# A change to a kernel

A Trainium2 kernel in raw Bass for eight cores. Each change is traced through the code before it is run; then its result is given, and at the end why.

## The inputs

From the reference program:

~~~python
kernel_name = 'mk_seq_preln_d4_jaxref_r8_8fc7a2'
~~~

The reference program's inputs, by name, type and shape, before any split over the cores:

~~~text
L0_attn_x: float32 [4, 512, 128]
L0_attn_g1: float32 [128]
L0_attn_b1: float32 [128]
L0_attn_Wqkv_a: float32 [128, 384]
L0_attn_bqkv_a: float32 [384]
L0_attn_Wp_a: float32 [128, 128]
L0_attn_bp_a: float32 [128]
L0_attn_Wqkv_s: float32 [128, 384]
L0_attn_bqkv_s: float32 [384]
L0_attn_Wo_s: float32 [128, 128]
L0_attn_bo_s: float32 [128]
L0_attn_Wo: float32 [128, 128]
L0_attn_bo: float32 [128]
L0_attn_gm: float32 [128]
L0_attn_bm: float32 [128]
L0_attn_W1: float32 [128, 512]
L0_attn_b1m: float32 [512]
L0_attn_W2: float32 [512, 128]
L0_attn_b2m: float32 [128]
L0_ffn_gate_w: float32 [8, 128]
L0_ffn_experts_gate_up: float32 [8, 352, 128]
L0_ffn_experts_down: float32 [8, 128, 176]
L0_ffn_shared_gate_w: float32 [352, 128]
L0_ffn_shared_up_w: float32 [352, 128]
L0_ffn_shared_down_w: float32 [128, 352]
L0_ffn_shared_expert_gate_w: float32 [1, 128]
L1_attn_ln_g: float32 [128]
L1_attn_ln_b: float32 [128]
L1_attn_qkv_w: float32 [384, 128]
L1_attn_qkv_b: float32 [384]
L1_attn_gate_w: float32 [128, 128]
L1_attn_gate_b: float32 [128]
L1_attn_proj_w: float32 [128, 128]
L1_attn_proj_b: float32 [128]
L1_ffn_gate_w: float32 [16, 128]
L1_ffn_gate_bias: float32 [16]
L1_ffn_Wg: float32 [16, 64, 128]
L1_ffn_Wu: float32 [16, 64, 128]
L1_ffn_Wd: float32 [16, 128, 64]
L1_ffn_Ws_g: float32 [128, 128]
L1_ffn_Ws_u: float32 [128, 128]
L1_ffn_Ws_d: float32 [128, 128]
L2_attn_ln_w: float32 [128]
L2_attn_ln_b: float32 [128]
L2_attn_Wi: float32 [64, 128]
L2_attn_bi: float32 [64]
L2_attn_Wf: float32 [64, 128]
L2_attn_bf: float32 [64]
L2_attn_Wz: float32 [64, 128]
L2_attn_bz: float32 [64]
L2_attn_Wo: float32 [64, 128]
L2_attn_bo: float32 [64]
L2_attn_Wp: float32 [128, 64]
L2_attn_bp: float32 [128]
L2_ffn_W_fc: float32 [512, 128]
L2_ffn_W_proj: float32 [128, 512]
L3_attn_wq: float32 [128, 128]
L3_attn_bq: float32 [128]
L3_attn_wk: float32 [128, 128]
L3_attn_bk: float32 [128]
L3_attn_wv: float32 [128, 128]
L3_attn_bv: float32 [128]
L3_attn_wo: float32 [128, 128]
L3_attn_bo: float32 [128]
L3_ffn_router_w: float32 [128, 8]
L3_ffn_router_b: float32 [8]
L3_ffn_w1: float32 [8, 128, 512]
L3_ffn_b1: float32 [8, 512]
L3_ffn_gate: float32 [8, 512]
L3_ffn_w2: float32 [8, 512, 128]
L3_ffn_b2: float32 [8, 128]
L3_ffn_sw1: float32 [128, 256]
L3_ffn_sb1: float32 [256]
L3_ffn_sgate: float32 [256]
L3_ffn_sw2: float32 [256, 128]
L3_ffn_sb2: float32 [128]
L3_ffn_shared_weight: float32 []
L3_ffn_ln_g: float32 [128]
L3_ffn_ln_b: float32 [128]
~~~

## The kernel

This version passes the check below. Parts that the changes do not touch are left out, as marked.

~~~python
from contextlib import ExitStack
import numpy as np
import concourse.bass as bass
from concourse import mybir
F32 = mybir.dt.float32
BF16 = mybir.dt.bfloat16
ALU = mybir.AluOpType
ACT = mybir.ActivationFunctionType
AX = mybir.AxisListType
P = 128
B, L, D, H = 4, 512, 128, 16
CORES = 8
CORES_PER_SEQ = CORES // B
E = D // H
NT = L // P
HALVES = 2
TPH = NT // HALVES
HALF = L // HALVES
OWN = L // CORES_PER_SEQ
OWN_TILES = OWN // P
VW = 32
GROUPS = H // 4
SCALE = float(E) ** -0.5
# ... lines 24 to 30 left out
def stacked_rows(g):
    first = 64 * (g // 4) + g % 4
    return slice(first, first + 4 * E, 4)
MOE = {"L0": dict(blocks=14, experts=8, table=9, topk=2),
# ... lines 35 to 86 left out
    nothing = np.full((P, P), NEG)
# ... lines 88 to 102 left out
def lay_out(x):
# ... lines 104 to 185 left out
    down = padded(np.concatenate([g["L0_ffn_experts_down"].transpose(1, 0, 2).reshape(D, -1),
# ... lines 187 to 190 left out
    down = np.concatenate([g["L1_ffn_Wd"].transpose(1, 0, 2).reshape(D, -1), g["L1_ffn_Ws_d"]], 1)
# ... lines 192 to 208 left out
    for core in range(CORES):
# ... lines 210 to 222 left out
def program(nc, T, at, shapes):
    with ExitStack() as ctx:
# ... lines 225 to 232 left out
        def S(name):
            if name in ONCE:
                return ONCE[name]
            if name not in phase["sems"]:
                phase["sems"][name] = phase["open"].enter_context(nc.semaphore(name.replace(".", "_")))
            return phase["sems"][name]
# ... lines 239 to 241 left out
        def end_phase(last=False):
# ... lines 243 to 250 left out
        PS = ctx.enter_context(nc.psum_tensor("PS", [P, 8, 512], F32))
        X = sb("X", [P, NT, D])
# ... lines 253 to 256 left out
        AT = sb("AT", [P, L])
        XS, OUT, QN = A2[:, 0:OWN_TILES, :], A2[:, OWN_TILES:, :], AT[:, 0:OWN]
        NTT = sb("NTT", [P, L])
        T0 = sb("T0", [P, L])
# ... lines 261 to 272 left out
        PR = sb("PR", [P, 8, 512])
# ... lines 274 to 278 left out
        N_INTO, N_DOWN = ({n: shapes[kind + n][1] for n in MOE} for kind in ("in", "down"))
        EARLY = sb("EARLY", [P, N_INTO["L0"] + N_DOWN["L0"]])
        assert N_DOWN["L3"] <= N_INTO["L0"] + N_DOWN["L0"]
        INTO = {"L0": EARLY[:, 0:N_INTO["L0"]], "L1": sb("into_L1", [P, N_INTO["L1"]]),
                "L3": sb("into_L3", [P, N_INTO["L3"]])}
        DOWN = {"L0": EARLY[:, N_INTO["L0"]:], "L1": sb("down_L1", [P, N_DOWN["L1"]]), "L3": EARLY[:, 0:N_DOWN["L3"]]}
# ... lines 285 to 316 left out
        def cf(name, a=0, b=None):
            o, n, r = at["cf"][name]
            return CF[:, o + a:o + (n if b is None else b)]
# ... lines 320 to 322 left out
        def row(name):
            o, n, r = at["rows"][name]
            return ROWS[0:1, o:o + n]
        def row_by(name, n):
            return row(name).unsqueeze(1).to_broadcast([1, n, P])
        def half(h):
            return slice(HALF * h, HALF * (h + 1))
        def tile(t):
            return slice(P * t, P * (t + 1))
        def bank(i):
            return PS[:, i, :]
        def hbank(i):
            return PS[:, i, 0:HALF]
# ... lines 336 to 359 left out
        def half_tiles(nt, hf):
            return range(nt // HALVES * hf, nt // HALVES * (hf + 1))
# ... lines 362 to 365 left out
        def vector_norm(v, k, link, before=None):
            src, nt, _ = NORMS[k]
            for hf in range(HALVES):
# ... lines 369 to 376 left out
                ts = slice(nt // HALVES * hf, nt // HALVES * (hf + 1))
# ... lines 378 to 383 left out
            for pos, which in enumerate(RSTDS[k]):
                dst = A2 if which == "second" else tok(T1) if k == "n0m" else A
                rstd = 5 if which == "second" else 1
                for hf in range(HALVES):
                    v.wait_ge(S("norm_rstd"), RSTD_AT[k] + len(RSTDS[k]) * hf + pos + 1)
                    for t in half_tiles(nt, hf):
                        v.tensor_scalar(dst[:, t, :], src[:, t, :], moments[:, t, 0:1], small[:, rstd, t:t + 1],
                                        ALU.subtract, ALU.mult).then_inc(S(k + "_" + which), 1)
        def gpsimd_norm(g, k):
            nt, n = NORMS[k][1], len(RSTDS[k])
            for hf in range(HALVES):
                ts = slice(nt // HALVES * hf, nt // HALVES * (hf + 1))
                g.wait_ge(S("norm_var"), RSTD_AT[k] + n * (hf + 1))
                if n == 1:
                    var, factor = (0, 1) if RSTDS[k] == ("first",) else (4, 5)
                    i = g.tensor_tensor(small[:, factor, ts], small[:, var, ts], small[:, 7, ts], ALU.pow)
                else:
# ... lines 401 to 408 stand in the diff
                pe.matmul(bank(b), cb("ident"), cb("mask_k"), start=True, stop=True, skip_group_check=True)
        def tensor_norm(pe, k, between=None):
            _, nt, results = NORMS[k]
            if k in WARM:
                keep_warm(pe, k, 3 if k == "n3" else 6)
            if between:
                between()
            for s, (src, _, affine) in enumerate(results):
                for hf in range(HALVES):
                    pe.wait_ge(S(k + ("_second" if src is A2 else "_first")), nt // HALVES * (hf + 1))
# ... lines 419 to 424 stand in the diff
            _, nt, results = NORMS[k]
            for s, (_, dst, affine) in enumerate(results):
                for hf in range(HALVES):
# ... lines 428 to 432 left out
                    else:
                        i = act.activation(dst[:, cols], turned, ACT.Identity, bias=affine[1], scale=affine[0])
# ... lines 435 to 444 left out
        def tensor_values(pe, a, hf):
            if a == "s":
                pe.wait_ge(S("a.v_in"), hf + 1)
            pe.matmul(hbank(4 + hf), row("ones"), row_by(a + "_bv", TPH), start=True, stop=True,
                      skip_group_check=True)
# ... lines 450 to 453 left out
        def tensor_qkv(pe, a):
# ... lines 455 to 462 left out
            if a == "l":
                for hf in range(HALVES):
                    wait_norm(pe, "n1", hf + 1)
# ... lines 466 to 478 left out
                    last = pe.matmul(PS[:, 6 + hf, t:t + 1], T2[:, tile(TPH * hf + t)], cf("ones"),
                                     start=(t == 0), stop=True, skip_group_check=True)
# ... lines 481 to 515 left out
        def scalar_qk(act, a):
# ... lines 517 to 522 left out
            def made(hf):
                for i in makes(a, hf):
                    n = count(a, hf, i)
                    dst, e, src = (T0, T1)[i][:, half(hf)], (T2, T3)[i][:, half(hf)], hbank(2 * i + hf)
                    bias = w(lay, a + ("_bq", "_bk")[i])
# ... lines 528 to 536 left out
            def made_s(i):
                act.wait_ge(S("a.p2"), both("a", 1))
                act.wait_ge(S("s.qk"), i + 1)
                if i == 0:
                    act.wait_ge(S("s.bias"), 1)
                bias, scale = (vec[:, 2:3], SCALE) if i == 0 else (w(lay, "s_bk"), 1.0)
# ... lines 543 to 554 left out
            elif a == "s":
                for i in range(2):
                    made_s(i)
            else:
# ... lines 559 to 565 stand in the diff
            return QM[:, TPH * hf:TPH * (hf + 1), j, :]
        def only(j):
            return cf("one_of_four", j, j + 1)
        def second_parts(act, a, hf):
# ... lines 570 to 585 left out
        def gpsimd_parts(g, chain, step):
# ... lines 587 to 594 left out
            else:
                hf, first = divmod(2 * (step - 4), 4)
# ... lines 597 to 602 left out
        def vector_qk(v, a, link):
            lay = LAYER[a]
            if a == "s":
                v.tensor_scalar(vec[:, 2:3], w("L0", "s_bq"), SCALE, None, ALU.mult).then_inc(S("s.bias"), 1)
# ... lines 607 to 611 left out
            def gated(hf):
                hs, ts = half(hf), slice(TPH * hf, TPH * (hf + 1))
                v.wait_ge(S("l.gate_mean"), hf + 1)
                link(v.tensor_scalar(GM[:, ts], PS[:, 6 + hf, 0:TPH], EPS, None, ALU.add))
                v.reciprocal(GM[:, ts], GM[:, ts]).then_inc(S("l.gate_inverse"), 1)
                v.wait_ge(S("l.gate_row"), hf + 1)
                link(v.tensor_tensor(T3[:, hs], hbank(6 + hf), T2[:, hs], ALU.mult))
                for i, (dst, bias) in enumerate(((T0, "_bq"), (T1, "_bk"))):
                    v.wait_ge(S("l.qk"), count(a, hf, i))
                    v.scalar_tensor_tensor(out=dst[:, hs], in0=hbank(2 * i + hf), scalar=w(lay, a + bias),
                                           in1=T3[:, hs], op0=ALU.add, op1=ALU.mult).then_inc(S("l.z"), 1)
# ... lines 623 to 652 left out
        def stack(eng, a, by, stages=range(4)):
            if a == "a" and by != "ACT":
                eng.wait_ge(S("zero_a"), 2)
            for stage, g in ISSUED[a][by]:
                if stage not in stages:
                    continue
                hf, part = STAGES[a][stage]
                c, heads = half(hf), slice(HPH * part, HPH * (part + 1))
                of = slice(HPH * E * part, HPH * E * (part + 1))
                q, k = Q_PARTS[g], K_PARTS[g]
                for n in sorted({q, k} if a != "f" or hf else {k}):
                    eng.wait_ge(S(a + f".p{n}"), both(a, hf))
                to = QK[a][stacked_rows(g), heads, :, c]
                parts = all_parts(a)[of, q:3 + k + 1:3 + k - q, c]
                if a == "f" and hf == 0:
                    to, parts = KS[a][stacked_rows(g), heads, c], parts_of(a, 1, k)[of, c]
                eng.dma_start(to, parts).then_inc(S(a + f".stacked{hf}{part}_{by}"), 16)
# ... lines 670 to 675 left out
        STEPS, UNITS = 8, 4
# ... lines 677 to 679 left out
        LEAD, TURN = {"a": 10, "f": 11}, {"a": 3, "f": 2}
# ... lines 681 to 686 left out
        def score_1(pe, a, n):
            step, u = divmod(n, UNITS)
            t, first = place(a, step)
# ... lines 690 to 692 left out
            if a == "a":
                lo = 1 if t == 0 else 0
                for j in range(2):
                    h = first + 2 * u + j
                    last = pe.matmul(PS[:, b, 256 * j + 128 * lo:256 * (j + 1)], QS[a][:, h, tile(t)],
                                     KS[a][:, h, P * (t - 1 + lo):P * (t + 1)], start=True, stop=True,
                                     skip_group_check=True)
# ... lines 700 to 749 left out
        def sync_max(sp, a, which=range(STEPS)):
            for step in which:
                t, first = place(a, step)
                sp.wait_ge(S(a + ".m_rows"), step + 1)
                sp.dma_start(QS[a][M_ROW:M_ROW + 3, first:first + HEADS[a], query_tile(a, t)], MR[0:3 * HEADS[a], :]
                             ).then_inc(S(a + ".m_in"), 16)
        def score_2(pe, a, n):
            step, u = divmod(n, UNITS)
            t, first = place(a, step)
# ... lines 759 to 763 left out
            if a == "a":
                pe.matmul(bank(b), cb("ident"), cb("mask_k0" if t == 0 else "mask_k"), start=True, stop=True,
                          skip_group_check=True)
# ... lines 767 to 804 left out
        def copy_out(act, a, o):
# ... lines 806 to 811 left out
            else:
                t, first = place(a, o)
                i = act.activation(BIG[:, first // 4, tile(t)], PS[:, 5 + o % 2, 0:P], ACT.Copy)
            i.then_inc(S(a + ".out"), 1)
        def steps(a):
            for s in range(-LEAD[a], ALL_UNITS):
                one = s + LEAD[a]
                turn = one // UNITS - 1 if one % UNITS == TURN[a] and one >= UNITS and one // UNITS <= STEPS else None
                if a == "a" and one // UNITS == 1:
                    turn = 0 if one == UNITS else None
                yield s, (one if one < ALL_UNITS else None), turn
        def tensor_softmax(pe, a):
# ... lines 824 to 827 left out
            keep_warm(pe, a + ".s1", 3)
            if a == "f":
                pe.wait_ge(S("m_zero"), 1)
            for s, one, turn in steps(a):
                if s == 0:
                    pe.wait_ge(S(a + ".v_in"), HALVES)
                    if a == "a":
# ... lines 835 to 846 stand in the diff
                    tensor_values(pe, "s", 0)
                if turn is not None and (a == "f" or turn):
                    turn_max(pe, a, turn)
# ... lines 850 to 859 left out
            values(pe, a, ALL_UNITS // PER[a] - 1)
        def scalar_softmax(act, a):
            every = 4 * PER[a]
# ... lines 863 to 868 stand in the diff
                        copy_out(act, a, s // every - 1)
            copy_out(act, a, ALL_UNITS // every - 1)
        def vector_softmax(v, a, link):
# ... lines 872 to 879 left out
        def k_turned(a, hf):
            first = HALF * hf if a == "s" else 0
# ... lines 882 to 895 left out
                last = pe.transpose(k_turned(a, hf)[:, tile(t)], T1[:, tile(TPH * hf + t)], cf("ident"))
# ... lines 897 to 930 left out
        def tensor_linear(pe, a):
# ... lines 932 to 957 left out
            for n in range(NT):
                if a == "s" and n == 1:
                    pe.wait_ge(S("a.ot"), 3)
# ... lines 961 to 967 left out
                    for i in range(GROUPS * (n + 1), GROUPS * (n + 2)):
                        tensor_linear_products(pe, a, i)
                if n == 0 and a == "l":
# ... lines 971 to 976 stand in the diff
            pe.matmul(PS[:, 6, half(hf)], w("L0", "Wp_a"), OT[:, half(hf)], start=True, stop=True
                      ).then_inc(S("a.proj"), 1)
        def vector_k_turned(v, a, hf):
            v.wait_ge(S(a + ".k_turned"), hf + 1)
            v.tensor_copy(T2[:, half(hf)], k_turned(a, hf)).then_inc(S(a + ".k_in"), 1)
        def vector_linear(v, a, link):
            mask = cf("causal").unsqueeze(1).to_broadcast([P, 4, P])
# ... lines 984 to 1038 left out
        GATHERS = {"a": ((0, 1, 0, 2), (7, 5, 2, 1), (3, 3, 3, 1)),
# ... lines 1040 to 1044 left out
        def gather_columns(a, step):
            first, n = GATHERS[a][step][2:]
# ... lines 1047 to 1053 left out
        def tensor_gather(pe, a, step):
            first, n = GATHERS[a][step][2:]
# ... lines 1056 to 1082 left out
        def tensor_bias(pe, bias, hf, nt=NT):
            per = nt // HALVES
            pe.matmul(PS[:, 4 + hf, 0:P * per], row("ones"), row_by(bias, per), start=True, stop=True,
                      skip_group_check=True)
        def tensor_back(pe, name, bias, lhs, rhs, depth=1, ready=None, nt=NT, late=(), early=False):
# ... lines 1088 to 1092 left out
            for hf in range(HALVES):
# ... lines 1094 to 1097 left out
                for t in range(per):
                    for k in range(depth):
                        last = pe.matmul(PS[:, 4 + hf, tile(t)], lhs(k, per * hf + t), rhs(k),
                                         start=(not bias and t == 0 and k == 0), stop=True,
                                         skip_group_check=True)
                last.then_inc(S(name), 1)
        def vector_back(v, name, dst, other, link, hf, nt=NT):
            per = nt // HALVES
            v.wait_ge(S(name), hf + 1)
            ts = slice(per * hf, per * (hf + 1))
# ... lines 1108 to 1110 left out
        TILES = {"L0": NT, "L1": NT, "L3": OWN_TILES}
        Y_BANK = 6
        def gate_block(m, b):
            return INTO[m][:, 2 * P * b:2 * P * b + P]
        def up_block(m, b):
            return INTO[m][:, 2 * P * b + P:2 * P * (b + 1)]
# ... lines 1117 to 1127 left out
        def turn_weights(pe, m, b):
            pe.wait_ge(S(m + ".cp"), 1)
            out = bank(b).bitcast(BF16)
            for t in range(TILES[m]):
                last = pe.transpose(out[0:3 * MOE[m]["table"], tile(t)], parts_by_tile(m)[:, t, :], cb("ident"))
            last.then_inc(S(m + ".ct_turned"), 1)
        def copy_weights(act, m, b):
            t3, n = 3 * MOE[m]["table"], P * TILES[m]
            act.wait_ge(S(m + ".ct_turned"), 1)
            act.activation(CT[0:t3, 0:n], bank(b).bitcast(BF16)[0:t3, 0:n], ACT.Copy).then_inc(S(m + ".ct_in"), 1)
# ... lines 1138 to 1145 stand in the diff
            return PR[:, 2 + b % 2, :]
        def GATED(b):
            home, i = divmod(b % GATED_SLOTS, 4)
            return (PR[:, 4 + i, :], BIG[:, i, :], QM[:, i, :, :].rearrange("p j q -> p (j q)"))[home]
        def tensor_experts(pe, m):
# ... lines 1151 to 1166 stand in the diff
                pe.matmul(weight_bank(m, b), HOT[m][:, tile(b)], CT[0:t3, :], start=True, stop=True
                          ).then_inc(S(m + ".weights"), 1)
# ... lines 1169 to 1191 stand in the diff
                if b >= 2:
                    act.wait_ge(S(m + ".gated"), b - 1)
                act.activation(SILU(b), bank(2 * (b % 2)), ACT.Silu).then_inc(S(m + ".silu"), 1)
            for b in range(AHEAD[m] - 1):
                silu(b)
            copy_weights(act, m, 4)
            for b in range(AHEAD[m] - 1, MOE[m]["blocks"]):
                silu(b)
            scalar_copy_y(act, m)
        def gated(v, m, b):
            v.wait_ge(S(m + ".silu"), b + 1)
            v.wait_ge(S(m + ".gate_up"), 2 * b + 2)
            if b >= GATED_SLOTS:
                v.wait_ge(S(m + ".hid"), b - GATED_SLOTS + 1)
            v.tensor_tensor(GATED(b), SILU(b), bank(2 * (b % 2) + 1), ALU.mult).then_inc(S(m + ".gated"), 1)
        def vector_experts(v, m):
            blocks = MOE[m]["blocks"]
            def hidden(b):
                v.wait_ge(S(m + ".gated"), b + 1)
                v.wait_ge(S(m + ".weights"), b + 1)
                if b >= 2:
# ... lines 1213 to 1221 stand in the diff
                    hidden(b)
# ... lines 1223 to 1244 stand in the diff
        FRONT = (0, 1, 2, 7)
        def tensor_experts_3(pe):
            t3, E1 = 3 * MOE["L3"]["table"], MOE["L3"]["table"]
            tensor_router(pe, "L3")
            pe.wait_ge(S("experts_L3"), 3 * 16)
            def products(p):
                if p == 3:
                    pe.wait_ge(S("L3.lg"), 1)
                elif p >= 4:
                    pe.wait_ge(S("L3.gelu"), 2 * (p - 3))
                for i in range(2):
                    last = pe.matmul(PS[:, FRONT[p % 4], OWN * i:OWN * (i + 1)], INTO["L3"][:, tile(2 * p + i)],
                                     AT[:, 0:OWN], start=True, stop=True, skip_group_check=True)
                last.then_inc(S("L3.front"), 1)
            def weights(e):
                if e >= 2:
                    pe.wait_ge(S("L3.hid"), PAIRS_PER_EXPERT * (e - 1))
                pe.matmul(PS[:, 3 + e % 2, 0:OWN], HOT["L3"][:, tile(e)], CT[0:t3, 0:OWN], start=True, stop=True
                          ).then_inc(S("L3.weights"), 1)
            def down(p):
                pe.wait_ge(S("L3.hid"), p + 1)
# ... lines 1266 to 1273 stand in the diff
            for t in range(OWN_TILES):
                last = pe.transpose(PS[0:E1, 5, tile(t)], CW[:, t, 0:E1], cf("ident"))
            last.then_inc(S("L3.c_turned"), 1)
            products(5)
            pe.wait_ge(S("L3.ct_in"), 1)
            weights(0)
            weights(1)
# ... lines 1281 to 1293 stand in the diff
            def gelu(p):
                if p >= 4:
                    act.wait_ge(S("L3.hid"), p - 3)
                act.wait_ge(S("L3.front"), p + 1)
                for i in range(2):
                    n = 2 * p + i
                    act.activation(PR[:, p % 4, OWN * i:OWN * (i + 1)], PS[:, FRONT[p % 4], OWN * i:OWN * (i + 1)],
                                   ACT.Gelu, bias=b1g[:, n:n + 1], scale=w("L3", "gate", n, n + 1)
# ... lines 1302 to 1306 left out
            act.activation(C32[0:E1, :], PS[0:E1, 5, 0:OWN], ACT.Copy).then_inc(S("L3.c_in"), 1)
# ... lines 1308 to 1310 left out
        def vector_experts_3(v):
            for p in range(PAIRS):
                e = p // PAIRS_PER_EXPERT
                v.wait_ge(S("L3.gelu"), 2 * (p + 1))
                v.wait_ge(S("L3.weights"), e + 1)
                if p >= 4:
                    v.wait_ge(S("L3.down"), p - 3)
                v.tensor_tensor(PR[:, 4 + p % 4, :].rearrange("p (i q) -> p i q", i=2),
                                PR[:, p % 4, :].rearrange("p (i q) -> p i q", i=2),
                                PS[:, 3 + e % 2, 0:OWN].unsqueeze(1).to_broadcast([P, 2, OWN]), ALU.mult
                                ).then_inc(S("L3.hid"), 1)
        def vector_last_norm(v):
            y = PS[:, 4:4 + OWN_TILES, 0:D]
            scaled = T1[:, 0:OWN].rearrange("p (t d) -> p t d", t=OWN_TILES)
            for t in range(OWN_TILES):
                v.wait_ge(S("L3.y_turned"), t + 1)
# ... lines 1327 to 1338 left out
        def rank_of(v, link, s, n, k, before, out, scratch, scratch2, halfway):
            G = s.shape[1]
# ... lines 1341 to 1343 left out
            bf = before.rearrange("p (i j) -> p i j", i=n).unsqueeze(1).to_broadcast(whole)
            s1 = scratch[:, 0:G * n * n].rearrange("p (g i j) -> p g i j", g=G, i=n)
# ... lines 1346 to 1396 left out
                link(v.tensor_tensor(sfc, sc, w("L1", "router1_b").unsqueeze(1).to_broadcast([P, nt, 16]), ALU.add))
# ... lines 1398 to 1460 left out
        def scalar_route(act, m):
            lg, sc, _, tmp = route_views(m)
            act.wait_ge(S(m + ".lg"), 1)
            act.activation(sc, tmp, ACT.Sigmoid if m == "L1" else ACT.Exp).then_inc(S(m + ".sg"), 1)
            if m == "L0":
                act.activation(small[:, 6, :], lg[:, :, 8], ACT.Exp, scale=-1.0).then_inc(S("L0.sw"), 1)
        def SPIKES(n):
            return PR[:, 6 + n % 2, :].bitcast(BF16)[:, HALF * (n // 2 % 2):HALF * (n // 2 % 2 + 1)]
        N = 64
        GATE_BANKS = (2, 3, 7, 0)
        LOG_IN, LOG_KEEP, IN_GATE, KEEP_GATE = (t[0:N, :] for t in (T0, T1, T2, T3))
        STABLE = big[0:N, 0:L + 1]
        Z_IN, Z_OUT = big[0:N, 2 * L:3 * L], big[0:N, 3 * L:4 * L]
        CELL, CELL_TANH = T0[0:N, :], T1[0:N, :]
        WALL_FIRST = at["L0"]["first"][0]
        CF_FIRST = at["cf"]["causal"][0]
        block = begin_phase()
        @block.sync
        def _(sp):
            sp.dma_start(flat(X), T["x"]).then_inc(S("x_in"), 16)
            sp.dma_start(WALL["L0"][:, 0:WALL_FIRST], T["wL0"][:, 0:WALL_FIRST]).then_inc(S("wall_L0_first"), 16)
            sp.dma_start(CB[:, :], T["cb"]).then_inc(S("cb_in"), 16)
            sp.dma_start(CF[:, CF_FIRST:], T["cf"][:, CF_FIRST:]).then_inc(S("cf_in"), 16)
            sp.dma_start(WALL["L0"][:, WALL_FIRST:], T["wL0"][:, WALL_FIRST:]).then_inc(S("wall_L0"), 16)
# ... lines 1485 to 1494 stand in the diff
            def bring_first(m):
                g.dma_start(INTO[m][:, :], T["in" + m]).then_inc(S("experts_" + m), 16)
                g.dma_start(HOT[m][:, :], T["hot" + m]).then_inc(S("experts_" + m), 16)
            def bring_down(m):
                g.dma_start(DOWN[m][:, :], T["down" + m]).then_inc(S("experts_" + m), 16)
# ... lines 1500 to 1510 left out
            g.wait_ge(S("a.m_in"), 16 * STEPS)
# ... lines 1512 to 1524 left out
            g.wait_ge(S("norm_rstd"), RSTD_AT["n1"])
# ... lines 1526 to 1530 left out
            g.wait_ge(S("L0.down"), MOE["L0"]["blocks"])
            bring_down("L3")
            g.wait_ge(S("norm_rstd"), RSTD_AT["n1f"])
# ... lines 1534 to 1541 left out
            g.wait_ge(S("L1.cp"), 1)
            g.tensor_tensor(flat(X), flat(X), flat(A), ALU.add).then_inc(S("x_plus_norm"), 1)
        @block.scalar
        def _(act):
            link = Link(act, S("scalar_chain"))
            act.dma_start(CF[:, 0:CF_FIRST], T["cf"][:, 0:CF_FIRST]).then_inc(S("ident_in"), 16)
# ... lines 1548 to 1551 left out
            act.activation(words("a", 1), small[:, 7, 0:1].unsqueeze(2).to_broadcast([P, H, HALF]), ACT.Copy, scale=0.0
                           ).then_inc(S("zero_a"), 1)
            act.wait_ge(S("wall_L0_first"), 16)
            scalar_norm(act, "n0")
# ... lines 1556 to 1561 stand in the diff
            scalar_norm(act, "n0m")
            for n in range(8):
                hf, m = divmod(n, 4)
                act.wait_ge(S("mlp.up"), n + 1)
                act.activation(BIG[:, m, half(hf)], hbank(m), ACT.Gelu, bias=w("L0", "b1m", m, m + 1)
                               ).then_inc(S("mlp.gelu"), 1)
            scalar_ready(link, ACT.Exp)
            scalar_norm(act, "n0f")
# ... lines 1570 to 1581 left out
        def _(v):
# ... lines 1583 to 1594 left out
            v.tensor_copy(T2[:, :], bank(K_TURNED["s"][0])).then_inc(S("s.k_in"), HALVES)
# ... lines 1596 to 1600 left out
                v.scalar_tensor_tensor(out=flat(A2)[:, half(hf)], in0=hbank((1, 7)[hf]), scalar=w("L0", "bo_s"),
                                       in1=flat(A2)[:, half(hf)], op0=ALU.add, op1=ALU.add
                                       ).then_inc(S("s.sum"), 1)
# ... lines 1604 to 1619 left out
        def _(pe):
# ... lines 1621 to 1625 left out
            def mlp_bias():
                pe.wait_ge(S("norm_stats"), TILES_AT["n0m"] + TPH + 1)
# ... lines 1628 to 1646 left out
            tensor_back(pe, "mixed", "bo", lambda k, t: flat(A2)[:, tile(t)], lambda k: w("L0", "Wo"),
                        ready=lambda hf: pe.wait_ge(S("s.sum"), hf + 1), early=True)
            tensor_norm(pe, "n0m", mlp_bias)
            for n in range(8):
                hf, m = divmod(n, 4)
                if n < 2:
                    wait_norm(pe, "n0m", n + 1)
# ... lines 1654 to 1657 left out
            tensor_back(pe, "mlp.back", "b2m", lambda k, t: BIG[:, k, tile(t)],
                        lambda k: w("L0", "W2", P * k, P * (k + 1)), depth=4,
                        ready=lambda hf: pe.wait_ge(S("mlp.gelu"), 4 * (hf + 1)), early=True)
            tensor_norm(pe, "n0f")
            tensor_experts(pe, "L0")
            tensor_norm(pe, "n1")
            tensor_qkv(pe, "l")
            tensor_linear_start(pe, "l")
            tensor_linear(pe, "l")
            tensor_back(pe, "l.back", "proj_b", lambda k, t: OT[:, tile(t)], lambda k: w("L1", "proj_w"),
# ... lines 1668 to 1673 stand in the diff
        @block.sync
        def _(sp):
            stack(sp, "f", "SP")
            sync_max(sp, "f")
            for t in range(OWN_TILES):
                sp.wait_ge(S("x_final"), t + 1)
                sp.dma_start(T["out"][:, tile(t)], OUT[:, t, :]).then_inc(S("out_done"), 16)
            sp.wait_ge(S("out_done"), 16 * OWN_TILES)
        @block.gpsimd
        def _(g):
# ... lines 1684 to 1687 left out
            g.tensor_tensor(b1g[:, :], w("L3", "b1"), w("L3", "gate"), ALU.mult).then_inc(S("L3.b1g"), 1)
            for step in range(SPIKE_STEPS):
                n = HALVES * step + 1
                g.wait_ge(S("spk.step"), n + 1)
                if step >= 2:
                    g.wait_ge(S("spk.counted"), n - 3)
                g.tensor_scalar(SPIKES(n), (T0, T1)[step % 2][:, half(1)], -1.0, None, ALU.is_lt
                                ).then_inc(S("spk.spiked_too"), 1)
# ... lines 1696 to 1700 left out
            g.tensor_scalar(flat(XO), flat(X)[:, half(0)], OWN_IN[:, 0:1], None, ALU.mult).then_inc(S("own_parts"), 1)
            g.tensor_scalar(XS.rearrange("p t d -> p (t d)"), flat(X)[:, half(1)], OWN_IN[:, 1:2], None, ALU.mult).then_inc(S("own_parts"), 1)
# ... lines 1703 to 1711 left out
        def _(act):
# ... lines 1713 to 1733 left out
            for step in range(SPIKE_STEPS):
# ... lines 1735 to 1739 left out
                act.activation(sign, (T0, T1)[step % 2][:, half(0)], ACT.Sign, scale=-0.5,
                               bias=small[:, 7, 0:1]).then_inc(S("spk.sign"), 1)
# ... lines 1742 to 1754 left out
        def _(v):
# ... lines 1756 to 1779 left out
            for n in range(8):
                v.wait_ge(S("spk.relu"), n + 1)
                v.scalar_tensor_tensor(out=BIG[:, n % 4, half(n // 4)], in0=hbank(n % 4), scalar=0.0,
                                       in1=PR[:, n % 4, 0:HALF], op0=ALU.max, op1=ALU.mult).then_inc(S("spk.h"), 1)
            def membrane(hf, step):
                return (T0, T1)[step % 2][:, half(hf)]
            for hf in range(HALVES):
                v.wait_ge(S("spk.back"), hf + 1)
                v.tensor_scalar(membrane(hf, 0), hbank(4 + hf), -1.0, None, ALU.mult).then_inc(S("spk.step"), 1)
            for step in range(1, SPIKE_STEPS):
                for hf in range(HALVES):
                    v.wait_ge(S("spk.step"), HALVES * (step - 1) + hf + 1)
                    v.scalar_tensor_tensor(out=T3[:, half(hf)], in0=membrane(hf, step - 1), scalar=0.9,
                                           in1=hbank(4 + hf), op0=ALU.mult, op1=ALU.subtract
                                           ).then_inc(S("spk.decay"), 1)
                for hf in range(HALVES):
                    v.wait_ge(S("spk.decay"), HALVES * (step - 1) + hf + 1)
                    if step >= 2:
                        v.wait_ge(S(("spk.sign", "spk.spiked_too")[hf]), step - 1)
                    v.scalar_tensor_tensor(out=membrane(hf, step), in0=membrane(hf, step - 1), scalar=-1.0,
                                           in1=T3[:, half(hf)], op0=ALU.is_lt, op1=ALU.add
                                           ).then_inc(S("spk.step"), 1)
            def spikes(hf):
                v.wait_ge(S("spk.counted"), HALVES * (SPIKE_STEPS - 1) + hf + 1)
                ts = slice(TPH * hf, TPH * (hf + 1))
# ... lines 1805 to 1810 left out
            vector_norm(v, "n3", link, spikes)
# ... lines 1812 to 1814 left out
            vector_norm(v, "n3f", link, lambda hf: (hf and vector_gather(v, "f", 1, link),
                                                    vector_back(v, "f.back", XO, XO, link, hf, OWN_TILES)))
            vector_route(v, "L3", link)
            link(v.tensor_tensor(XO[:, :, :], XO[:, :, :],
                                 w("L3", "ln_b3").unsqueeze(1).to_broadcast([P, OWN_TILES, D]), ALU.add))
            vector_experts_3(v)
# ... lines 1821 to 1829 stand in the diff
                pe.matmul(PS[0:N, GATE_BANKS[i], :], w("L2", m), NTT[:, :], start=(i >= 2), stop=True,
                          skip_group_check=True).then_inc(S("g.proj"), 1)
            for hf in range(HALVES):
                tensor_bias(pe, "bp", hf)
            keep_warm(pe, "g.back", 6)
            tensor_back(pe, "g.back", "bp", lambda k, t: OT[0:N, tile(t)], lambda k: w("L2", "Wp"),
                        ready=lambda hf: pe.wait_ge(S("g.h"), hf + 1), early=True)
            tensor_norm(pe, "n2f")
            for n in range(8):
                hf, m = divmod(n, 4)
                if n < 2:
                    wait_norm(pe, "n2f", n + 1)
                if n >= 4:
                    pe.wait_ge(S("spk.h"), n - 3)
                pe.matmul(hbank(n % 4), w("L2", "W_fc", P * m, P * (m + 1)), AT[:, half(hf)],
                          start=True, stop=True).then_inc(S("spk.up"), 1)
            tensor_back(pe, "spk.back", None, lambda k, t: BIG[:, k, tile(t)],
                        lambda k: w("L2", "W_proj", P * k, P * (k + 1)), depth=4,
                        ready=lambda hf: pe.wait_ge(S("spk.h"), 4 * (hf + 1)))
            for n in range(HALVES * SPIKE_STEPS):
                keep_warm(pe, "spk", 3)
                pe.wait_ge(S(("spk.spiked", "spk.spiked_too")[n % HALVES]), n // HALVES + 1)
                pe.matmul(hbank(6 + n % HALVES), cb("ident"), SPIKES(n), start=(n < HALVES), stop=True,
                          skip_group_check=True).then_inc(S("spk.counted"), 1)
            tensor_norm(pe, "n3")
# ... lines 1855 to 1866 left out
            tensor_norm(pe, "n3f")
            tensor_experts_3(pe)
        end_phase(last=True)
# ... lines 1870 to 1883 left out
~~~

## The check

Each version is built for the chip and then run in the instruction-level simulator with its race detector on. The run must end, and the outputs must be finite and agree with the reference within bounds. A version can fail by a data race, a semaphore race, a deadlock, NaN or inf, wrong values, a read of memory that it has not written, or a refusal by the build. The simulator fills memory that was never written with NaN and refuses most reads of bytes that still belong to an earlier tile.

## Change 1, to the kernel above

~~~diff
--- before.py
+++ after.py
@@ -401,8 +401,8 @@
                     i = g.tensor_tensor(small[:, 1:6:4, ts], small[:, 0:5:4, ts],
                                         small[:, 7, ts].unsqueeze(1).to_broadcast([P, 2, nt // HALVES]), ALU.pow)
                 i.then_inc(S("norm_rstd"), n)
-        WARM = {"x": 8, "n0m": 7, "n0f": 9, "n1": 13, "n1f": 10, "n2": 9, "last": 6, "n2f": 12, "n3": 12, "n3f": 9, "a.s1": 2, "f.s1": 16,
-                "lead": 1, "s.ot": 4, "l.ot": 4, "f.ot": 2, "l.turn": 8, "g.back": 22, "spk": 2,
+        WARM = {"x": 8, "n0m": 7, "n0f": 9, "n1": 13, "n1f": 10, "n2": 9, "last": 6, "tail": 4, "between": 2, "f.lead": 2, "n2f": 12, "n3": 12, "n3f": 5, "a.s1": 4, "f.s1": 20,
+                "lead": 1, "s.ot": 4, "l.ot": 4, "f.ot": 6, "l.turn": 8, "g.back": 22, "spk": 2,
                 "L3.ct": 1, "L3.weights": 3}
         def keep_warm(pe, what, b):
             for _ in range(WARM[what]):
@@ -419,6 +419,8 @@
                     for i, t in enumerate(half_tiles(nt, hf)):
                         last = pe.transpose(PS[:, 2 * s + hf, tile(i)], src[:, t, :], cf("ident"))
                     last.then_inc(S("norm_turned"), 1)
+                    if hf == 0 and k in ("n0f", "n1f", "n2f", "n3"):
+                        keep_warm(pe, "between", 3 if k == "n3" else 6)
         def scalar_ready(link, fn):
             link(link.eng.activation(vec[:, 1:2], small[:, 7, 0:1], fn))
         def scalar_norm(act, k):
@@ -559,7 +561,8 @@
                 for hf in range(HALVES):
                     made(hf)
                     second_parts(act, a, hf)
-                stack(act, a, "ACT")
+                if a == "f":
+                    stack(act, a, "ACT")
         def queries(hf):
             return tok(T0)[:, TPH * hf:TPH * (hf + 1), :]
         def spread_queries(hf, j):
@@ -835,12 +838,13 @@
                         pe.wait_ge(S("s.v_in"), HALVES)
                 if a == "a" and turn == 0:
                     pe.wait_ge(S("s.relu"), 2)
+                    keep_warm(pe, "between", 3)
                     turn_max(pe, a, turn)
                 if one in HEADS_COME[a]:
                     for stage in HEADS_COME[a][one]:
                         wait_stacked(pe, a, stage)
                 if s < 0:
-                    keep_warm(pe, "lead", 3)
+                    keep_warm(pe, "lead" if a == "a" else "f.lead", 3)
                 if one is not None:
                     score_1(pe, a, one)
                 if a == "a" and one == UNITS - 1:
@@ -863,6 +867,8 @@
             for s, _, turn in steps(a):
                 if turn is not None:
                     copy_max(act, a, turn)
+                    if a == "a" and turn == 0:
+                        stack(act, a, "ACT", range(3, 4))
                 if s >= 0:
                     exp_2(act, a, s)
                     if s % every == PER[a] + 1 and s >= every:
@@ -971,6 +977,7 @@
                     tensor_turn_k(pe, a, 1)
                 if n == 0 and a == "s":
                     tensor_proj(pe, 1)
+            keep_warm(pe, "tail", 0)
             tensor_gather(pe, a, NT - 1)
         def tensor_proj(pe, hf):
             wait_ot(pe, "a", hf)
@@ -1138,8 +1145,11 @@
         AHEAD = {"L0": 6, "L1": 9}
         GATED_SLOTS = 12
         WEIGHT_BANKS = {"L0": (4, 7), "L1": (4, 7, 0, 1)}
+        LAST_WEIGHTS = {"L0": {10: 0, 11: 1, 12: 4, 13: 7}, "L1": {}}
         def weight_bank(m, b):
-            return bank(WEIGHT_BANKS[m][b % len(WEIGHT_BANKS[m])])
+            return bank(LAST_WEIGHTS[m].get(b, WEIGHT_BANKS[m][b % len(WEIGHT_BANKS[m])]))
+        BY_TOKEN = 2
+        TOKEN_BANKS = (5, 2)
         def HID(b):
             return PR[:, b % 2, :]
         def SILU(b):
@@ -1151,16 +1161,22 @@
             blocks, t3 = MOE[m]["blocks"], 3 * MOE[m]["table"]
             tensor_router(pe, m)
             pe.wait_ge(S("experts_" + m), 3 * 16)
-            def products(b):
-                s = b % 2
+            def gate_product(b):
                 if b >= 2:
                     pe.wait_ge(S(m + ".gated"), b - 1)
-                pe.matmul(bank(2 * s), gate_block(m, b), AT[:, :], start=True, stop=True
+                pe.matmul(bank(2 * (b % 2)), gate_block(m, b), AT[:, :], start=True, stop=True
                           ).then_inc(S(m + ".gate_up"), 1)
-                pe.matmul(bank(2 * s + 1), up_block(m, b), AT[:, :], start=True, stop=True
+            def up_product(b):
+                pe.matmul(bank(2 * (b % 2) + 1), up_block(m, b), AT[:, :], start=True, stop=True
                           ).then_inc(S(m + ".gate_up"), 1)
+            def products(b):
+                gate_product(b)
+                up_product(b)
             def weights(b):
-                if b >= spare:
+                if b in LAST_WEIGHTS[m]:
+                    pe.wait_ge(S(m + ".gated"), blocks - 1)
+                    pe.wait_ge(S(m + ".hid"), blocks - 4)
+                elif b >= spare:
                     pe.wait_ge(S(m + ".hid"), b - spare + 1)
                 elif b >= 2:
                     pe.wait_ge(S(m + ".gated"), blocks)
@@ -1169,23 +1185,50 @@
             def down(b):
                 pe.wait_ge(S(m + ".hid"), b + 1)
                 pe.matmul(bank(Y_BANK), DOWN[m][:, tile(b)], HID(b), start=(b == 0),
-                          stop=(b == blocks - 1)).then_inc(S(m + ".down"), 1)
+                          stop=(b == blocks - BY_TOKEN - 1)).then_inc(S(m + ".down"), 1)
+            def last_down(hf):
+                for b in range(blocks - BY_TOKEN, blocks):
+                    pe.wait_ge(S(m + ".hid"), b + 1)
+                    if hf and b == blocks - BY_TOKEN:
+                        pe.wait_ge(S(m + ".gated"), blocks)
+                    for i, t in enumerate(half_tiles(NT, hf)):
+                        last = pe.matmul(PS[:, TOKEN_BANKS[hf], tile(i)], HID(b)[:, tile(t)], DOWN[m][:, tile(b)],
+                                         start=(b == blocks - BY_TOKEN and i == 0), stop=True, skip_group_check=True)
+                    if hf == HALVES - 1:
+                        last.then_inc(S(m + ".down"), 1)
             ahead, spare = AHEAD[m], len(WEIGHT_BANKS[m])
             for b in range(ahead - 1):
                 products(b)
             turn_weights(pe, m, 4)
-            products(ahead - 1)
+            gate_product(ahead - 1)
             pe.wait_ge(S(m + ".ct_in"), 1)
-            for b in range(spare):
-                weights(b)
-            for first in range(0, blocks, 2):
-                for b in range(first, min(first + 2, blocks)):
+            weights(0)
+            weights(1)
+            up_product(ahead - 1)
+            early = sorted(LAST_WEIGHTS[m])
+            for first in range(0, blocks - BY_TOKEN, 2):
+                for b in range(first, min(first + 2, blocks - BY_TOKEN)):
                     down(b)
+                    if b == 0:
+                        for other in range(2, spare):
+                            weights(other)
                 for b in range(first + spare, min(first + spare + 2, blocks)):
-                    weights(b)
+                    if b not in early:
+                        weights(b)
                 for b in range(first + ahead, min(first + ahead + 2, blocks)):
                     products(b)
-            tensor_turn_y(pe, m)
+                    if b == blocks - 1:
+                        for late in early:
+                            weights(late)
+            for hf in range(HALVES):
+                last_down(hf)
+                add_y(pe, m, hf)
+        def add_y(pe, m, hf):
+            pe.wait_ge(S(m + ".y"), hf + 1)
+            for i, t in enumerate(half_tiles(NT, hf)):
+                last = pe.matmul(PS[:, TOKEN_BANKS[hf], tile(i)], T0[:, tile(t)], cf("ident"), start=False, stop=True,
+                                 skip_group_check=True)
+            last.then_inc(S(m + ".y_turned"), 1)
         def scalar_experts(act, m):
             def silu(b):
                 act.wait_ge(S(m + ".gate_up"), 2 * b + 1)
@@ -1213,9 +1256,10 @@
                     v.wait_ge(S(m + ".down"), b - 1)
                 v.tensor_tensor(HID(b), GATED(b), weight_bank(m, b), ALU.mult).then_inc(S(m + ".hid"), 1)
             done = GATED_IN_ROUTE[m]
-            for b in range(done, AHEAD[m]):
+            for b in range(done, AHEAD[m] - 1):
                 gated(v, m, b)
             hidden(0)
+            gated(v, m, AHEAD[m] - 1)
             hidden(1)
             for first in range(0, blocks, 2):
                 for b in range(first + 2, min(first + 4, blocks)):
@@ -1223,22 +1267,16 @@
                 for b in range(first + AHEAD[m], min(first + AHEAD[m] + 2, blocks)):
                     gated(v, m, b)
         def scalar_copy_y(act, m):
-            act.wait_ge(S(m + ".down"), PAIRS if m == "L3" else MOE[m]["blocks"])
+            act.wait_ge(S(m + ".down"), PAIRS - 1 if m == "L3" else MOE[m]["blocks"] - BY_TOKEN)
             for hf in range(HALVES):
                 cols = half_of(TILES[m], hf)
                 act.activation(T0[:, cols], bank(Y_BANK)[:, cols], ACT.Copy).then_inc(S(m + ".y"), 1)
-        def tensor_turn_y(pe, m):
-            for hf in range(HALVES):
-                pe.wait_ge(S(m + ".y"), hf + 1)
-                for i, t in enumerate(half_tiles(TILES[m], hf)):
-                    last = pe.transpose(PS[:, 4 + hf, tile(i)], T0[:, tile(t)], cf("ident"))
-                last.then_inc(S(m + ".y_turned"), 1)
         def vector_add_experts(v, m, link, hf):
             v.wait_ge(S(m + ".y_turned"), hf + 1)
             if m == "L1":
                 v.wait_ge(S("x_plus_norm"), 1)
             ts = slice(TPH * hf, TPH * (hf + 1))
-            link(v.tensor_tensor(X[:, ts, :], X[:, ts, :], hbank(4 + hf).rearrange(
+            link(v.tensor_tensor(X[:, ts, :], X[:, ts, :], hbank(TOKEN_BANKS[hf]).rearrange(
                 "p (t d) -> p t d", t=TPH), ALU.add))
         PAIRS = MOE["L3"]["blocks"] // 2
         PAIRS_PER_EXPERT = L3_PER_EXPERT // 2
@@ -1266,8 +1304,17 @@
                 for i in range(2):
                     last = pe.matmul(PS[:, Y_BANK, 0:OWN], DOWN["L3"][:, tile(2 * p + i)],
                                      PR[:, 4 + p % 4, OWN * i:OWN * (i + 1)], start=False,
-                                     stop=(p == PAIRS - 1 and i == 1))
+                                     stop=(p == PAIRS - 2 and i == 1))
                 last.then_inc(S("L3.down"), 1)
+            def last_down(t):
+                p = PAIRS - 1
+                pe.wait_ge(S("L3.hid"), p + 1)
+                for i in range(2):
+                    pe.matmul(PS[:, 4 + t, 0:D], PR[:, 4 + p % 4, OWN * i + P * t:OWN * i + P * (t + 1)],
+                              DOWN["L3"][:, tile(2 * p + i)], start=(i == 0), stop=True, skip_group_check=True)
+                pe.wait_ge(S("L3.y"), t + 1)
+                pe.matmul(PS[:, 4 + t, 0:D], T0[:, tile(t)], cf("ident"), start=False, stop=True,
+                          skip_group_check=True).then_inc(S("L3.y_turned"), 1)
             for p in range(5):
                 products(p)
             turn_weights(pe, "L3", 3)
@@ -1281,13 +1328,14 @@
             pe.wait_ge(S("L3.c_in"), 1)
             pe.matmul(PS[:, Y_BANK, 0:OWN], w("L3", "b2"), C32[0:E1, :], start=True, stop=False)
             products(6)
-            for p in range(PAIRS):
+            for p in range(PAIRS - 1):
                 down(p)
                 if p + 7 < PAIRS:
                     products(p + 7)
                 if p % PAIRS_PER_EXPERT == 1 and p // PAIRS_PER_EXPERT + 2 < E1:
                     weights(p // PAIRS_PER_EXPERT + 2)
-            tensor_turn_y(pe, "L3")
+            for t in range(OWN_TILES):
+                last_down(t)
         def scalar_experts_3(act):
             E1 = MOE["L3"]["table"]
             act.wait_ge(S("L3.b1g"), 1)
@@ -1485,10 +1533,12 @@
             sp.wait_ge(S("zero_a"), 2)
             sp.dma_start(KS["a"][M_ROW:M_ROW + 3, :, :], T["ones_rows"].rearrange("p (h t) -> p h t", h=H)
                          ).then_inc(S("ones_in"), 16)
-            stack(sp, "a", "SP", range(3))
+            stack(sp, "a", "SP", range(2))
             sync_max(sp, "a", range(1))
+            stack(sp, "a", "SP", range(2, 3))
+            sync_max(sp, "a", range(1, 2))
             stack(sp, "a", "SP", range(3, 4))
-            sync_max(sp, "a", range(1, STEPS))
+            sync_max(sp, "a", range(2, STEPS))
         @block.gpsimd
         def _(g):
             chain = Link(g, S("gpsimd_chain"))
@@ -1556,6 +1606,7 @@
             scalar_qk(act, "a")
             act.wait_ge(S("wall_L0"), 16)
             scalar_qk(act, "s")
+            stack(act, "a", "ACT", range(2, 3))
             scalar_softmax(act, "a")
             scalar_linear(act, "s")
             scalar_ready(link, ACT.Gelu)
@@ -1668,6 +1719,9 @@
                         ready=lambda hf: (hf and keep_warm(pe, "l.ot", 0), wait_ot(pe, "l", hf)), late=(1,))
             tensor_norm(pe, "n1f")
             tensor_experts(pe, "L1")
+            for i, bias in enumerate(("bi", "bf")):
+                pe.matmul(PS[0:N, GATE_BANKS[i], :], row(bias), row_by("ones", NT), start=True, stop=True,
+                          skip_group_check=True)
             keep_warm(pe, "last", 7)
         end_phase()
         block = begin_phase()
@@ -1821,9 +1875,6 @@
             vector_last_norm(v)
         @block.tensor
         def _(pe):
-            for i, bias in enumerate(("bi", "bf")):
-                pe.matmul(PS[0:N, GATE_BANKS[i], :], row(bias), row_by("ones", NT), start=True, stop=True,
-                          skip_group_check=True)
             tensor_norm(pe, "n2")
             wait_norm(pe, "n2", 2)
             for i, m in enumerate(("Wi", "Wf", "Wz", "Wo")):
~~~

### Trace

1. The hunks in order.
 - WARM counts change, with new keys "tail", "between", "f.lead".
 - tensor_norm: filler matmuls in bank 6 (bank 3 for n3) after half 0.
 - scalar_qk: the ACT stacking now runs there only for "f".
 - tensor_softmax: filler in bank 3, and "f.lead".
 - scalar_softmax: ACT stage 3 after copy_max 0.
 - tensor_linear: filler in bank 0 before the last gather.
 - LAST_WEIGHTS, BY_TOKEN = 2, TOKEN_BANKS = (5, 2).
 - tensor_experts: product order, last_down, add_y; semaphores gated, hid, down, y, y_turned.
 - vector_experts: the last early gated moves behind hidden(0).
 - scalar_copy_y thresholds; tensor_turn_y removed; vector_add_experts reads the token banks.
 - L3: last_down into banks 4 and 5.
 - SP and ACT stacking order for "a".
 - The bi/bf matmuls move from phase 3's start to the end of phase 2, in GATE_BANKS 2 and 3.

2. Fillers in tensor_norm. Does bank 6 or 3 hold live data? The same function has just run `keep_warm(pe, k, 3 if k == "n3" else 6)` for all four names, so the same bank has just been overwritten. After half 0 of s = 0, ACT reads bank 0, not 6 or 3. Had n3 a second result, bank 3 would be filled before its own transposes and on the same in-order queue. Nothing is lost here.

3. Stacking of "a". ACT now issues stages 2 and 3, SP stages 0 and 1, then max 0, stage 2, max 1, stage 3. Could PE need stage 2 before m_rows 1? Turn 0 comes at one = 4, ahead of the HEADS_COME wait of that trip; turn 1 comes at one = 11. HEADS_COME, ISSUED and place are left out, so neither this order nor the absence of ACT entries for stages 0 and 1 can be settled.

4. L0 products and weights, blocks 14, ahead 6, spare 2. Products 0..4, turn_weights, gate 5, ct_in, weights 0 and 1, up 5. DVE: gated up to 4, hidden(0), gated(5), hidden(1). gated(5) needs gate_up 12, posted by up 5, which waits for nothing on DVE beyond gated 4 from its gate. First = 0: down 0, down 1, weights 2 and 3, products 6 and 7. First = 6: down 6 and 7, weights 8 and 9, products 12 and 13, then weights 10..13. Those wait gated >= 13 and hid >= 10.

5. Do banks 0, 1, 4, 7 stand free then? gated(12), the 13th gated, is the last reader of bank 1 and has waited for silu(12), the last reader of bank 0; weights 8 and 9 in banks 4 and 7 are read by hidden(8) and hidden(9), the tenth hid. DVE reaches gated(12) after hidden(9), which needs down >= 8, posted by down(7) in the same trip. No cycle: hidden(10) needs weights 11 increments and down 9, given by down(8).

6. L0 tail. down(b) runs to b = 11, so down stands at 12; scalar_copy_y waits for 14 - 2 = 12 and reads bank 6, which PE no longer writes. last_down(1) adds two increments, reaching 14, which is what `g.wait_ge(S("L0.down"), MOE["L0"]["blocks"])` needs before EARLY is overwritten. hidden(13) needs down >= 12, met by down(11).

7. Shape and bits of last_down. HID tile as stationary [hidden, tokens] and DOWN [hidden, D] give [tokens, D]. Bank 5: start only for b = 12, i = 0; it clears the whole bank's bits, i = 1 overwrites on clear bits, b = 13 adds. add_y adds T0.T through the identity with start False. The arithmetic holds. Bank 2, half 1: block 13's gate product was there, and the wait on gated >= 14 covers silu(13) and gated(13).

8. L1. Its block count is not printed; `elif b >= 2` waiting for gated >= blocks with ahead 9 fits 9. Products 0..7, gate 8, weights 0 and 1, up 8. down(0) then weights 2 and 3 in banks 0 and 1, waiting gated 9; gated(8) lies after hidden(0) on DVE and does not need hidden(1). Weights 4 and 5 wait hid 1 and 2. The last down is 6, count 7 = 9 - 2. That runs through.

9. L0 hand-over to n1. DVE reads bank 2 for half 1 in vector_add_experts. n1's transposes wait for norm results that come from the updated X, and its filler uses bank 6, whose reader ACT was waited for by `pe.wait_ge(S(m + ".y"), hf + 1)`. So bank 2 has time to be read in L0.

10. L1 hand-over. What does PE do after add_y(pe, "L1", 1)? That call ends in `last.then_inc(S(m + ".y_turned"), 1)` on matmuls into `PS[:, TOKEN_BANKS[hf], tile(i)]` with hf = 1, bank 2. The next printed PE lines are `for i, bias in enumerate(("bi", "bf"))` with `pe.matmul(PS[0:N, GATE_BANKS[i], :], row(bias), ..., start=True`. GATE_BANKS = (2, 3, 7, 0), so i = 0 writes bank 2, partitions 0..63, all 512 columns.

11. Who reads bank 2 at that moment? vector_add_experts, hf = 1, waits y_turned >= 2 and then reads `hbank(TOKEN_BANKS[hf])`, bank 2, columns 0..255, all partitions. It also waits x_plus_norm, and both semaphores are incremented in this phase, so the read lies in this phase. PE has no wait between its y_turned increment and the bias matmul: wait_ge on y >= 2 came earlier and concerns ACT. The phase barrier stands after the matmul now, where before it stood in front of it.

12. Does something else order them? The y_turned increment only lets DVE start; DVE's read then competes with PE's next write, which is already next in the queue. The Trainium skill's page on PSUM says that a TensorE write and a VectorE read of one bank and quadrant together raise a collision error, and even without it the values of partitions 0..63 would be the input-gate bias. Under the old code the turned Y lay in banks 4 and 5, so the move alone would have been harmless; with bank 2 as token bank it is not.

13. L3 briefly. Down count PAIRS - 1 matches scalar_copy_y; last_down waits hid = PAIRS, so the weights in bank 4 have been read, and C32 was copied from bank 5 under L3.c_in. Banks 4 and 5 are each read only after y_turned t + 1. Clean. The "tail" filler in bank 0 and the filler in bank 3 of the "a" pass cannot be fully checked, since lines that bear on these banks are left out.

14. Weighing: the bank 2 write against the unordered DVE read at the end of L1's experts is present on every schedule, as no printed wait lies between. The stacking order remains an unseen, lesser risk of deadlock that would come earlier. The forecast is a race between PE's bias matmul and DVE's add of L1's second half.

Verdict before the run: it fails with a data race (chance of passing: 4 in 100).

### Result

The version failed with a data race.

~~~text
PsumBankConflict: PSUM bank conflict (core 0): DVE READ(PS) and the earlier PE WRITE(PS) both use PSUM bank 2, partitions 0-31, and nothing orders them: the earlier instruction is PE instruction #956 and engine DVE is only synchronized with PE instructions through #955.
Prior Instruction I-2787 :  PE Matmult out=[dt.float32@PS_set+1024:[[4096, 64], [1, 512]]] in=[dt.float32@ROWS_set+1280:[[1408, 1], [0, 4], [1, 128]], dt.float32@ROWS_set+768:[[1408, 1], [1, 64]]] start_tensor_calc=True stop_tensor_calc=True tile_size=(32, 64) tile_position=(0, 0) 
Current Instruction I-1458 : DVE TensorTensor wait:S[x_plus_norm]>=1 out=[dt.float32@X_set+256:[[512, 128], [1, 256]]] in=[dt.float32@X_set+256:[[512, 128], [1, 256]], dt.float32@PS_set+1024:[[4096, 128], [1, 256]]] op=AluOpType.add  update:S[vector_chain]++1
~~~

## Trying a fix

Steps 10 to 12 found this fault: PE instruction #956 is the "bi" matmul into bank 2, and DVE, synchronized only through #955, still reads bank 2 into X_set+256. The matmul needs a wait on that read's completion, which keeps the hoist.

~~~diff
--- before.py
+++ after.py
@@ -1277,6 +1277,7 @@
                 v.wait_ge(S("x_plus_norm"), 1)
             ts = slice(TPH * hf, TPH * (hf + 1))
-            link(v.tensor_tensor(X[:, ts, :], X[:, ts, :], hbank(TOKEN_BANKS[hf]).rearrange(
-                "p (t d) -> p t d", t=TPH), ALU.add))
+            v.tensor_tensor(X[:, ts, :], X[:, ts, :], hbank(TOKEN_BANKS[hf]).rearrange(
+                "p (t d) -> p t d", t=TPH), ALU.add).then_inc(S(m + ".added"), 1)
+            v.wait_ge(S(m + ".added"), hf + 1)
         PAIRS = MOE["L3"]["blocks"] // 2
         PAIRS_PER_EXPERT = L3_PER_EXPERT // 2
@@ -1720,4 +1721,5 @@
             tensor_norm(pe, "n1f")
             tensor_experts(pe, "L1")
+            pe.wait_ge(S("L1.added"), HALVES)
             for i, bias in enumerate(("bi", "bf")):
                 pe.matmul(PS[0:N, GATE_BANKS[i], :], row(bias), row_by("ones", NT), start=True, stop=True,
~~~

DVE's two adds raise "L1.added" to 2 on completion, and PE's bias matmuls wait for it, so bank 2 is rewritten only after the read. No cycle arises: the adds need only earlier y_turned increments and Pool's x_plus_norm. DVE's own wait replaces the one likely made by link. The risks are the left-out Link code, one more semaphore per phase, and a fault in phase 3 that the early stop hid; they are moderate. Chance of passing: 82 in 100.

The patched version passed the check.

The run confirms that the wait on "L1.added" orders the bias write after DVE's read; the patched version was not run on a chip. The fault is cured and the hoist kept, but the "bf" matmul and the "last" filler no longer overlap that read. "one more semaphore per phase" is inexact: "L0.added" and "L1.added" are two names, both reached in the phase that the first printed `block = begin_phase()` opens, and the phase after it gains none. That later phase is the one that the try calls phase 3; it is the second of the two that the printed code opens. Link's wait was a guess at left-out lines.

## Why change 1 failed

The message's rule, with the Trainium skill's page on PSUM behind it, is that two engines must not be on one bank and quadrant at once, so a TensorE write needs an order against VectorE's read even though the read was free to start first. In the kernel before the change the phase end stood between the read and the bias matmul, and the turned Y lay in banks 4 and 5. A chip may raise PSUM_COLLISION and add bias values into X.

The trace in hindsight. The forecast was right, and steps 10 to 12 decided it. Step 1 numbers the phases wrongly: the printed code opens two, and the bi/bf matmuls move from the start of the second to the end of the first. The forecast does not rest on those numbers. In step 4 the order of products 12 and 13 before weights 10 to 13 matches `if b == blocks - 1` standing after `products(b)`. The weights wait of 13 and 10, the 12 downs before the copy and the total of 14 all recount correctly. Step 8 took L1's 9 blocks as a guess, and steps 3 and 13 rested on left-out lines. The patched version keeps the new stacking order and passes, so the doubt about a deadlock there is settled for the simulator.

To carry over. When a matmul is moved ahead of a phase end, list the last accesses by the other engines to its PSUM bank in the phase it now joins, using the bank constants as the same change leaves them, and see that something orders the matmul after each.
